# Start credit on the attention phase's cross-engine loop semaphores, with matching shifts in their waits

A Trainium2 kernel in raw Bass, reviewed for correctness before it was run.

## The reference

~~~python
import numpy as np
import jax
import jax.numpy as jnp
def _softmax(x, axis=-1):
    return jax.nn.softmax(x, axis=axis)
def _gelu(x):
    return jax.nn.gelu(x, approximate=True)
def _silu(x):
    return jax.nn.silu(x)
def _sigmoid(x):
    return jax.nn.sigmoid(x)
def _layernorm(x, axis=-1, eps=1e-05):
    m = jnp.mean(x, axis=axis, keepdims=True)
    v = jnp.var(x, axis=axis, keepdims=True)
    return (x - m) / jnp.sqrt(v + eps)
def _scatter_add(tgt, idx, src, axis=0):
    return tgt.at[idx].add(src)
def _segment_sum(src, seg, n):
    return jax.ops.segment_sum(src, seg, n)
kernel_name = 'mk_recurrent_d1_jaxref_r8_840321'
def setup_inputs(seed: int=0):
    np.random.seed(seed)
    _w = jnp.asarray
    def _L0_attn_setup():
        import jax, jax.numpy as jnp
        import numpy as np
        B, S, HID = (1, 256, 512)
        NH, NKV = (32, 8)
        HD = HID // NH
        GROUPS = NH // NKV
        ROPE_THETA = 10000.0
        def _rope_cos_sin(seq_len, head_dim, dtype=jnp.float32):
            inv_freq = 1.0 / ROPE_THETA ** (jnp.arange(0, head_dim, 2, dtype=jnp.float32) / head_dim)
            t = jnp.arange(seq_len, dtype=jnp.float32)
            freqs = jnp.outer(t, inv_freq)
            emb = jnp.concatenate([freqs, freqs], axis=-1)
            return (jnp.cos(emb).astype(dtype), jnp.sin(emb).astype(dtype))
        def _rotate_half(x):
            x1, x2 = jnp.split(x, 2, axis=-1)
            return jnp.concatenate([-x2, x1], axis=-1)
        def _apply_rope(x, cos, sin):
            return x * cos[None, None] + _rotate_half(x) * sin[None, None]
        key = jax.random.key(seed)
        k1, k2, k3, k4, k5 = jax.random.split(key, 5)
        return {'hidden_states': jax.random.normal(k1, (B, S, HID), jnp.float32), 'Wq': jax.random.normal(k2, (NH * HD, HID), jnp.float32) * 0.02, 'Wk': jax.random.normal(k3, (NKV * HD, HID), jnp.float32) * 0.02, 'Wv': jax.random.normal(k4, (NKV * HD, HID), jnp.float32) * 0.02, 'Wo': jax.random.normal(k5, (HID, NH * HD), jnp.float32) * 0.02}
    _L0_attn_in = _L0_attn_setup()
    def _L0_ffn_setup():
        import jax, jax.numpy as jnp
        import numpy as np
        TOP_K = 2
        SCALING = 32.0 / 64.0
        key = jax.random.key(seed)
        ks = jax.random.split(key, 6)
        Bsz, S, Din, Dout, R, E = (4, 256, 512, 512, 64, 16)
        x = jax.random.normal(ks[0], (Bsz, S, Din), dtype=jnp.float32)
        base_w = jax.random.normal(ks[1], (Dout, Din), dtype=jnp.float32) * 0.02
        base_b = jax.random.normal(ks[2], (Dout,), dtype=jnp.float32) * 0.02
        A = jax.random.normal(ks[3], (R, Din), dtype=jnp.float32) * (1.0 / np.sqrt(Din))
        B = jax.random.normal(ks[4], (E, Dout, R), dtype=jnp.float32) * 0.02
        router_w = jax.random.normal(ks[5], (E, Din), dtype=jnp.float32) * 0.02
        return {'x': x, 'base_w': base_w, 'base_b': base_b, 'A': A, 'B': B, 'router_w': router_w}
    _L0_ffn_in = _L0_ffn_setup()
    _d = {'L0_attn_hidden_states': _L0_attn_in['hidden_states'], 'L0_attn_Wq': _L0_attn_in['Wq'], 'L0_attn_Wk': _L0_attn_in['Wk'], 'L0_attn_Wv': _L0_attn_in['Wv'], 'L0_attn_Wo': _L0_attn_in['Wo'], 'L0_ffn_base_w': _L0_ffn_in['base_w'], 'L0_ffn_base_b': _L0_ffn_in['base_b'], 'L0_ffn_A': _L0_ffn_in['A'], 'L0_ffn_B': _L0_ffn_in['B'], 'L0_ffn_router_w': _L0_ffn_in['router_w']}
    _x0 = _d['L0_attn_hidden_states']
    _d['L0_attn_hidden_states'] = jax.random.normal(jax.random.fold_in(jax.random.key(seed), 1), (2, 1024, 512), dtype=_x0.dtype)
    del _x0
    return _d
def reference(L0_attn_hidden_states, L0_attn_Wq, L0_attn_Wk, L0_attn_Wv, L0_attn_Wo, L0_ffn_base_w, L0_ffn_base_b, L0_ffn_A, L0_ffn_B, L0_ffn_router_w):
    def _L0_attn_ref(hidden_states, Wq, Wk, Wv, Wo):
        import jax, jax.numpy as jnp
        import numpy as np
        B, S, HID = (1, 256, 512)
        NH, NKV = (32, 8)
        HD = HID // NH
        GROUPS = NH // NKV
        ROPE_THETA = 10000.0
        def _rope_cos_sin(seq_len, head_dim, dtype=jnp.float32):
            inv_freq = 1.0 / ROPE_THETA ** (jnp.arange(0, head_dim, 2, dtype=jnp.float32) / head_dim)
            t = jnp.arange(seq_len, dtype=jnp.float32)
            freqs = jnp.outer(t, inv_freq)
            emb = jnp.concatenate([freqs, freqs], axis=-1)
            return (jnp.cos(emb).astype(dtype), jnp.sin(emb).astype(dtype))
        def _rotate_half(x):
            x1, x2 = jnp.split(x, 2, axis=-1)
            return jnp.concatenate([-x2, x1], axis=-1)
        def _apply_rope(x, cos, sin):
            return x * cos[None, None] + _rotate_half(x) * sin[None, None]
        bsz, q_len, _ = hidden_states.shape
        q = (hidden_states @ Wq.T).reshape(bsz, q_len, NH, HD).transpose(0, 2, 1, 3)
        k = (hidden_states @ Wk.T).reshape(bsz, q_len, NKV, HD).transpose(0, 2, 1, 3)
        v = (hidden_states @ Wv.T).reshape(bsz, q_len, NKV, HD).transpose(0, 2, 1, 3)
        cos, sin = _rope_cos_sin(q_len, HD, hidden_states.dtype)
        q = _apply_rope(q, cos, sin)
        k = _apply_rope(k, cos, sin)
        k = jnp.repeat(k, GROUPS, axis=1)
        v = jnp.repeat(v, GROUPS, axis=1)
        scale = 1.0 / jnp.sqrt(jnp.asarray(HD, hidden_states.dtype))
        logits = jnp.einsum('bhqd,bhkd->bhqk', q, k) * scale
        causal = jnp.tril(jnp.ones((q_len, q_len), dtype=bool))
        logits = jnp.where(causal[None, None], logits, jnp.finfo(logits.dtype).min)
        attn = jax.nn.softmax(logits, axis=-1)
        out = jnp.einsum('bhqk,bhkd->bhqd', attn, v)
        out = out.transpose(0, 2, 1, 3).reshape(bsz, q_len, NH * HD)
        return out @ Wo.T
    def _L0_ffn_ref(x, base_w, base_b, A, B, router_w):
        import jax, jax.numpy as jnp
        import numpy as np
        TOP_K = 2
        SCALING = 32.0 / 64.0
        base_out = jnp.einsum('bsi,oi->bso', x, base_w) + base_b
        res_hidden = jnp.einsum('bsi,ri->bsr', x, A)
        logits = jnp.einsum('bsi,ei->bse', x, router_w)
        probs = jax.nn.softmax(logits, axis=-1)
        topw, topi = jax.lax.top_k(probs, TOP_K)
        topw = topw / (jnp.sum(topw, axis=-1, keepdims=True) + 1e-06)
        num_experts = B.shape[0]
        combine = jnp.sum(jax.nn.one_hot(topi, num_experts, dtype=x.dtype) * topw[..., None], axis=-2)
        delta = jnp.einsum('bse,bsr,eor->bso', combine, res_hidden, B)
        return base_out + delta * SCALING
    x = L0_attn_hidden_states
    xn = _layernorm(x, axis=-1)
    s = _L0_attn_ref(xn, L0_attn_Wq, L0_attn_Wk, L0_attn_Wv, L0_attn_Wo)
    g = _silu(_L0_ffn_ref(xn, L0_ffn_base_w, L0_ffn_base_b, L0_ffn_A, L0_ffn_B, L0_ffn_router_w))
    x = x + s * g
    return x
_drawn_inputs = setup_inputs
def setup_inputs(seed=0):
    import zlib
    import numpy as np
    out = dict(_drawn_inputs(seed))
    spreads = {}
    factors = {'L0_attn_Wq': 8.0,
     'L0_attn_Wk': 8.0,
     'L0_attn_Wv': 7.322,
     'L0_attn_Wo': 7.47,
     'L0_ffn_base_w': 8.0,
     'L0_ffn_base_b': 8.0,
     'L0_ffn_A': 8.0,
     'L0_ffn_B': 8.0,
     'L0_ffn_router_w': 8.0}
    for name, (base, spread) in spreads.items():
        noise = np.random.default_rng([zlib.crc32(name.encode()), seed]).standard_normal(out[name].shape)
        drawn = base * np.exp(spread * noise) if base else spread * noise
        out[name] = jnp.asarray(drawn.astype(out[name].dtype))
    for name, factor in factors.items():
        out[name] = (out[name] * factor).astype(out[name].dtype)
    return out
~~~

## The kernel before

This version passed the check below.

~~~python
from contextlib import ExitStack
import numpy as np
import concourse.bass as bass
from concourse import mybir
ALU = mybir.AluOpType
ACT = mybir.ActivationFunctionType
AX_X = mybir.AxisListType.X
F32 = mybir.dt.float32
BF16 = mybir.dt.bfloat16
P = 128
BANK = 512
BATCH, SEQ, HID = 2, 1024, 512
HEADS, KV_HEADS, HEAD_DIM = 32, 8, 16
HALF = HEAD_DIM // 2
GROUP = HEADS // KV_HEADS
RANK, EXPERTS = 64, 16
TOKENS = BATCH * SEQ
TILES = TOKENS // P
KC = HID // P
CHUNK = BANK
CHUNKS = TOKENS // CHUNK
CT = CHUNK // P
QT = SEQ // P
STEPS = BATCH * KV_HEADS
ZC = EXPERTS * RANK // P
MASKED = -1.0e38
SCALE = HEAD_DIM ** -0.5
LN_EPS = 1e-5
TOP_EPS = 1e-6
LORA_SCALING = 32.0 / 64.0
QUERY_PARTS = (0, 0, 0, 1, 1, 2)
KEY_PARTS = (0, 1, 2, 0, 1, 0)
TERMS = len(QUERY_PARTS) * HEAD_DIM
SHIFT_PARTS = 2
ROWS = TERMS + SHIFT_PARTS
POSITIONS = [(c, j, max(0, P * j - BANK * c)) for c in range(SEQ // BANK) for j in range((c + 1) * BANK // P)]
NPOS = len(POSITIONS)
LAST_OF_HALF = [max(v for v, p in enumerate(POSITIONS) if p[0] == c) for c in range(2)]
FIRST_OF_HALF = [min(v for v, p in enumerate(POSITIONS) if p[0] == c) for c in range(2)]
MAX_UNITS = [(i, h, k0, min(BANK, P * (i + 1) - k0), k0 + BANK >= P * (i + 1))
             for i in range(QT) for h in range(GROUP) for k0 in range(0, P * (i + 1), BANK)]
NMAX = len(MAX_UNITS)
MAX_AT = range(2, 10)
MAX_PER = NMAX // len(MAX_AT)
P_SLOTS = 3
S_CREDIT = 2
P_CREDIT = 3
def project(nc, T, DR):
    with ExitStack() as ctx:
        def sb(name, shape, dt=F32):
            return ctx.enter_context(nc.sbuf_tensor(name, shape, dt))
        def sem(name):
            return ctx.enter_context(nc.semaphore(name))
        ps = ctx.enter_context(nc.psum_tensor("prj_ps", [P, 8, BANK], F32))
        x = sb("x", [P, 2, CT, HID])
        xnT = sb("xnT", [P, 2, KC, CHUNK])
        wq = sb("wq", [P, KC, HID])
        wk = sb("wk", [P, KC, KV_HEADS * HEAD_DIM])
        wvr = sb("wvr", [P, KC, KV_HEADS * HEAD_DIM + EXPERTS])
        wa = sb("wa", [P, KC, P])
        cos = sb("cos", [P, SEQ])
        sin = sb("sin", [P, SEQ])
        stats = sb("stats", [P, CT, 6])
        mv = sb("mv", [P, CT, 2])
        std = sb("std", [P, CT])
        rstd = sb("rstd", [P, CT])
        prod = sb("prod", [P, 4, CHUNK])
        rot = sb("rot", [P, 2, 2, CHUNK])
        parts = sb("parts", [P, 2, 3, 2, CHUNK], BF16)
        spare = T["oT"][:, :, :].rearrange("p t n -> p (t n)")
        def take(*shape):
            nonlocal spare
            n = int(np.prod(shape))
            names = "abcd"[:len(shape)]
            v = spare[:, 0:n]
            spare = spare[:, n:]
            if len(shape) > 1:
                v = v.rearrange(f"p ({' '.join(names)}) -> p {' '.join(names)}", **dict(zip(names, shape)))
            return v
        rest = take(2, 2, CHUNK)
        logit = take(TILES, EXPERTS)
        rt = take(10, TILES, EXPERTS)
        rs = take(8, TILES)
        place = take(TILES, EXPERTS)
        combT = take(2, P)
        x_in = [sem(f"x_in{i}") for i in range(2)]
        w_in = sem("w_in")
        w2_in = sem("w2_in")
        rope_in = sem("rope_in")
        masks_made = sem("masks_made")
        ln_step = sem("ln_step")
        var_ready = sem("var_ready")
        std_ready = sem("std_ready")
        xn_ready = sem("xn_ready")
        tr_done = sem("tr_done")
        xt_ready = sem("xt_ready")
        xd_out = [sem(f"xd_out{i}") for i in range(2)]
        qk_proj = sem("qk_proj")
        rope_read = sem("rope_read")
        rope_add = sem("rope_add")
        hi_ready = sem("hi_ready")
        rest_ready = sem("rest_ready")
        mid_ready = sem("mid_ready")
        low_ready = sem("low_ready")
        parts_out = [sem(f"parts_out{i}") for i in range(2)]
        va_proj = sem("va_proj")
        va_read = sem("va_read")
        rt_step = sem("rt_step")
        shifted = sem("shifted")
        expd = sem("expd")
        comb_ready = sem("comb_ready")
        comb_tr = sem("comb_tr")
        comb_copied = sem("comb_copied")
        comb_out = sem("comb_out")
        NR = 3
        block = ctx.enter_context(nc.Block())
        def rot_rows(r):
            return P if r % NR < 2 else KV_HEADS * HALF
        @block.sync
        def _(sp):
            def load_x(ck):
                if ck >= 2:
                    sp.wait_ge(tr_done, ck - 1)
                sp.dma_start(x[:, ck % 2], DR["x"][CHUNK * ck:CHUNK * (ck + 1), :].rearrange(
                    "(t p) n -> p t n", p=P)).then_inc(x_in[ck % 2], 16)
            load_x(0)
            for dst, src in ((wq, "wq"), (wk, "wk"), (wvr, "wvr"), (wa, "wa")):
                sp.dma_start(dst[:, :, :], DR[src].rearrange("(c p) n -> p c n", p=P)).then_inc(w_in, 16)
            load_x(1)
            sp.dma_start(cos[:, :], DR["cos"]).then_inc(rope_in, 16)
            sp.dma_start(sin[:, :], DR["sin"]).then_inc(rope_in, 16)
            for dst, src in ((T["base"], "base"), (T["wB"], "wB"), (T["wo"], "wo")):
                sp.dma_start(dst[:, :, :], DR[src].rearrange("(c p) n -> p c n", p=P)).then_inc(w2_in, 16)
            sp.dma_start(T["bias"][:, :], DR["bias"].to_broadcast([P, HID])).then_inc(w2_in, 16)
            for ck in range(CHUNKS):
                b, off = divmod(ck * CHUNK, SEQ)
                sp.wait_ge(xt_ready, KC * (ck + 1))
                for t in range(CT):
                    sp.dma_start(DR["xn_tiles"][CT * ck + t],
                                 xnT[:, ck % 2, :, P * t:P * (t + 1)]).then_inc(xd_out[ck % 2], 16)
                if ck + 2 < CHUNKS:
                    load_x(ck + 2)
                for k in range(NR):
                    r = NR * ck + k
                    rows = rot_rows(r)
                    for part, ready in enumerate((hi_ready, mid_ready, low_ready)):
                        sp.wait_ge(ready, r + 1)
                        for o in range(2):
                            if k < 2:
                                dst = DR["q_parts"][part, b, 16 * k:16 * k + 16, HALF * o:HALF * (o + 1),
                                                    off:off + CHUNK]
                            else:
                                dst = DR["k_parts"][b, :, part, HALF * o:HALF * (o + 1), off:off + CHUNK]
                            sp.dma_start(dst, parts[0:rows, r % 2, part, o, :]).then_inc(parts_out[r % 2], 16)
            for half in range(2):
                sp.wait_ge(comb_copied, half + 1)
                sp.dma_start(DR["combine"][half * P:(half + 1) * P, :], combT[:, half, :]).then_inc(comb_out, 16)
            sp.wait_ge(comb_out, 32)
            sp.wait_ge(w2_in, 64)
            n0, n1 = (NR * CHUNKS + 1) // 2, NR * CHUNKS // 2
            sp.wait_ge(parts_out[0], 96 * n0)
            sp.wait_ge(parts_out[1], 96 * n1)
            for i in range(2):
                sp.wait_ge(xd_out[i], 16 * CT * CHUNKS // 2)
        @block.gpsimd
        def _(pool):
            ident, identb, seen, late = T["ident"], T["identb"], T["max_mask"], T["exp_mask"]
            pool.memset(ident[:, :], 0.0).then_inc(masks_made, 1)
            pool.memset(seen[:, :], 0.0).then_inc(masks_made, 1)
            pool.memset(late[:, :], 0.0).then_inc(masks_made, 1)
            pool.memset(rt[:, 9], 0.0).then_inc(masks_made, 1)
            pool.wait_ge(masks_made, 4)
            pool.affine_select(out=ident[:, :], in_=ident[:, :], compare_op=ALU.not_equal, fill=1.0, base=0,
                               pattern=[[-1, P]], channel_multiplier=1).then_inc(masks_made, 1)
            pool.affine_select(out=seen[:, BANK - P:BANK], in_=seen[:, BANK - P:BANK], compare_op=ALU.is_ge,
                               fill=MASKED, base=0, pattern=[[-1, P]], channel_multiplier=1).then_inc(masks_made, 1)
            pool.affine_select(out=late[:, :], in_=late[:, :], compare_op=ALU.is_ge, fill=MASKED, base=0,
                               pattern=[[1, P]], channel_multiplier=-1).then_inc(masks_made, 1)
            pool.iota(place[:, :, :], pattern=[[0, TILES], [-1, EXPERTS]], base=EXPERTS, channel_multiplier=0,
                      allow_small_or_imprecise_dtypes=True).then_inc(masks_made, 1)
            pool.wait_ge(masks_made, 5)
            pool.tensor_copy(identb[:, :], ident[:, :]).then_inc(masks_made, 1)
            for r in range(NR * CHUNKS):
                rows, s = rot_rows(r), r % 2
                pool.wait_ge(hi_ready, r + 1)
                if r >= 2:
                    pool.wait_ge(low_ready, r - 1)
                pool.tensor_tensor(rest[0:rows, s], rot[0:rows, s], parts[0:rows, s, 0],
                                   ALU.subtract).then_inc(rest_ready, 1)
                pool.wait_ge(mid_ready, r + 1)
                pool.wait_ge(rest_ready, r + 1)
                pool.tensor_tensor(parts[0:rows, s, 2], rest[0:rows, s], parts[0:rows, s, 1],
                                   ALU.subtract).then_inc(low_ready, 1)
        @block.tensor
        def _(pe):
            def product(out, lhsT, rhs):
                for c in range(KC):
                    ins = pe.matmul(out, lhsT(c), rhs(c), start=(c == 0), stop=(c == KC - 1))
                return ins
            pe.wait_ge(masks_made, 9)
            for ck in range(CHUNKS):
                s = ck % 2
                if ck:
                    pe.wait_ge(va_read, 3 * ck)
                    pe.wait_ge(rope_read, NR * ck)
                for t in range(CT):
                    pe.wait_ge(xn_ready, CT * ck + t + 1)
                    for c in range(KC):
                        ins = pe.transpose(ps[:, c, P * t:P * (t + 1)], x[:, s, t, P * c:P * (c + 1)],
                                           T["ident"][:, :])
                ins.then_inc(tr_done, 1)
                if ck == 0:
                    pe.wait_ge(w_in, 64)
                pe.wait_ge(xt_ready, KC * (ck + 1))
                for k in range(2):
                    if ck:
                        pe.wait_ge(rope_read, NR * (ck - 1) + k + 1)
                    for o in range(2):
                        ins = product(ps[:, 4 + 2 * k + o, :],
                                      lambda c: wq[:, c, P * (2 * k + o):P * (2 * k + o + 1)],
                                      lambda c: xnT[:, s, c, :])
                    ins.then_inc(qk_proj, 1)
                product(ps[:, 0, :], lambda c: wk[:, c, :], lambda c: xnT[:, s, c, :]).then_inc(qk_proj, 1)
                product(ps[:, 1, :], lambda c: wa[:, c, :], lambda c: xnT[:, s, c, :]).then_inc(va_proj, 1)
                W = KV_HEADS * HEAD_DIM + EXPERTS
                for t in range(CT):
                    ins = product(ps[:, 2 + t // 2, W * (t % 2):W * (t % 2 + 1)],
                                  lambda c: xnT[:, s, c, P * t:P * (t + 1)], lambda c: wvr[:, c, :])
                    if t % 2:
                        ins.then_inc(va_proj, 1)
            pe.wait_ge(comb_ready, 1)
            pe.wait_ge(va_read, 3 * CHUNKS)
            for half in range(2):
                ins = pe.transpose(ps[:, half, 0:P],
                                   rt[:, 8, 8 * half:8 * half + 8, :].rearrange("p t e -> p (t e)"), T["ident"][:, :])
            ins.then_inc(comb_tr, 1)
        @block.scalar
        def _(act):
            def root(ck):
                act.wait_ge(var_ready, ck + 1)
                if ck:
                    act.wait_ge(xn_ready, CT * ck)
                act.activation(std[:, :], mv[:, :, 1], ACT.Sqrt).then_inc(std_ready, 1)
            root(0)
            for ck in range(CHUNKS):
                s = ck % 2
                b, off = divmod(ck * CHUNK, SEQ)
                act.wait_ge(tr_done, ck + 1)
                if ck >= 2:
                    act.wait_ge(xd_out[s], 16 * CT * (ck // 2))
                for c in range(2):
                    act.copy(xnT[:, s, c, :], ps[:, c, :]).then_inc(xt_ready, 1)
                if ck + 1 < CHUNKS:
                    root(ck + 1)
                for k in range(NR):
                    r = NR * ck + k
                    rows, q = rot_rows(r), r % 2
                    act.wait_ge(rope_add, 2 * (r + 1))
                    if r >= 2:
                        act.wait_ge(parts_out[q], 96 * (r // 2))
                    act.copy(parts[0:rows, q, 0], rot[0:rows, q]).then_inc(hi_ready, 1)
                    act.wait_ge(rest_ready, r + 1)
                    act.copy(parts[0:rows, q, 1], rest[0:rows, q]).then_inc(mid_ready, 1)
                act.wait_ge(va_proj, 3 * ck + 1)
                act.copy(T["hT"][:, CHUNK * ck:CHUNK * (ck + 1)], ps[:, 1, :]).then_inc(va_read, 1)
                W, V = KV_HEADS * HEAD_DIM + EXPERTS, KV_HEADS * HEAD_DIM
                for d in range(2):
                    act.wait_ge(va_proj, 3 * ck + 2 + d)
                    pair = ps[:, 2 + d, 0:2 * W].rearrange("p (t n) -> p t n", t=2)
                    tile = off // P + 2 * d
                    for t in range(2):
                        ins = act.copy(T["v"][:, b, :, tile + t, :],
                                       pair[:, t, 0:V].rearrange("p (g d) -> p g d", g=KV_HEADS))
                    ins = act.copy(logit[:, CT * ck + 2 * d:CT * ck + 2 * d + 2, :], pair[:, :, V:W])
                    ins.then_inc(va_read, 1)
            act.wait_ge(shifted, 1)
            act.activation(rt[:, 1], rt[:, 0], ACT.Exp).then_inc(expd, 1)
            act.wait_ge(comb_tr, 1)
            for half in range(2):
                act.copy(combT[:, half, :], ps[:, half, 0:P]).then_inc(comb_copied, 1)
        @block.vector
        def _(dve):
            ln = [0]
            def norm_chunk(ck):
                s = ck % 2
                dve.wait_ge(x_in[s], 16 * (ck // 2 + 1))
                if ck:
                    dve.wait_ge(xn_ready, CT * ck)
                for t in range(CT):
                    dve.bn_stats(stats[:, t, :], x[:, s, t, :]).then_inc(ln_step, 1)
                ln[0] += CT
                dve.wait_ge(ln_step, ln[0])
                for t in range(CT):
                    dve.bn_aggr(mv[:, t, :], stats[:, t, :]).then_inc(ln_step, 1)
                ln[0] += CT
                dve.wait_ge(ln_step, ln[0])
                dve.tensor_scalar(mv[:, :, 1], mv[:, :, 1], LN_EPS, None, ALU.add).then_inc(var_ready, 1)
                dve.wait_ge(std_ready, ck + 1)
                dve.reciprocal(rstd[:, :], std[:, :]).then_inc(ln_step, 1)
                ln[0] += 1
                dve.wait_ge(ln_step, ln[0])
                for t in range(CT):
                    dve.tensor_scalar(x[:, s, t, :], x[:, s, t, :], mv[:, t, 0:1], rstd[:, t:t + 1],
                                      ALU.subtract, ALU.mult).then_inc(xn_ready, 1)
            norm_chunk(0)
            for ck in range(CHUNKS):
                s = ck % 2
                off = ck * CHUNK % SEQ
                dve.wait_ge(tr_done, ck + 1)
                if ck >= 2:
                    dve.wait_ge(xd_out[s], 16 * CT * (ck // 2))
                for c in range(2, KC):
                    dve.tensor_copy(xnT[:, s, c, :], ps[:, c, :]).then_inc(xt_ready, 1)
                if ck + 1 < CHUNKS:
                    norm_chunk(ck + 1)
                if ck == 0:
                    dve.wait_ge(rope_in, 32)
                for k in range(NR):
                    r = NR * ck + k
                    rows, q = rot_rows(r), r % 2
                    dve.wait_ge(qk_proj, r + 1)
                    if r:
                        dve.wait_ge(rope_add, 2 * r)
                    if k < 2:
                        first, second, lo = ps[:, 4 + 2 * k, :], ps[:, 5 + 2 * k, :], 0
                    else:
                        first, second, lo = ps[0:rows, 0, :], ps[rows:2 * rows, 0, :], rows
                    ct, st = cos[0:rows, off:off + CHUNK], sin[0:rows, off:off + CHUNK]
                    ct2, st2 = cos[lo:lo + rows, off:off + CHUNK], sin[lo:lo + rows, off:off + CHUNK]
                    dve.tensor_tensor(prod[0:rows, 0], first, ct, ALU.mult)
                    dve.tensor_tensor(prod[0:rows, 1], second, st2, ALU.mult)
                    dve.tensor_tensor(prod[0:rows, 2], second, ct2, ALU.mult)
                    dve.tensor_tensor(prod[0:rows, 3], first, st, ALU.mult).then_inc(rope_read, 1)
                    dve.wait_ge(rope_read, r + 1)
                    if r >= 2:
                        dve.wait_ge(rest_ready, r - 1)
                        dve.wait_ge(hi_ready, r - 1)
                    dve.tensor_tensor(rot[0:rows, q, 0], prod[0:rows, 0], prod[0:rows, 1],
                                      ALU.subtract).then_inc(rope_add, 1)
                    dve.tensor_tensor(rot[0:rows, q, 1], prod[0:rows, 2], prod[0:rows, 3],
                                      ALU.add).then_inc(rope_add, 1)
            steps = [0]
            def link(ins):
                steps[0] += 1
                ins.then_inc(rt_step, 1)
                dve.wait_ge(rt_step, steps[0])
            def wide(a):
                return a.unsqueeze(2).to_broadcast([P, TILES, EXPERTS])
            dve.wait_ge(va_read, 3 * CHUNKS)
            link(dve.tensor_reduce(rs[:, 0], logit[:, :, :], AX_X, ALU.max))
            dve.tensor_tensor(rt[:, 0], logit[:, :, :], wide(rs[:, 0]), ALU.subtract).then_inc(shifted, 1)
            dve.wait_ge(expd, 1)
            link(dve.tensor_reduce(rs[:, 1], rt[:, 1], AX_X, ALU.add))
            link(dve.reciprocal(rs[:, 2], rs[:, 1]))
            link(dve.tensor_tensor(rt[:, 2], rt[:, 1], wide(rs[:, 2]), ALU.mult))
            dve.wait_ge(masks_made, 9)
            for best, weights in ((0, 2), (1, 4)):
                link(dve.tensor_reduce(rs[:, 3 + best], rt[:, weights], AX_X, ALU.max))
                link(dve.tensor_tensor(rt[:, 5], rt[:, weights], wide(rs[:, 3 + best]), ALU.is_equal))
                link(dve.tensor_tensor(rt[:, 5], rt[:, 5], place[:, :, :], ALU.mult))
                link(dve.tensor_reduce(rs[:, 5], rt[:, 5], AX_X, ALU.max))
                link(dve.tensor_tensor(rt[:, 6 + best], rt[:, 5], wide(rs[:, 5]), ALU.is_equal))
                if best == 0:
                    link(dve.scalar_tensor_tensor(out=rt[:, 4], in0=rt[:, 6], scalar=-2.0, in1=rt[:, 2],
                                                  op0=ALU.mult, op1=ALU.add))
            link(dve.scalar_tensor_tensor(out=rs[:, 6], in0=rs[:, 3], scalar=TOP_EPS, in1=rs[:, 4],
                                          op0=ALU.add, op1=ALU.add))
            link(dve.reciprocal(rs[:, 7], rs[:, 6]))
            link(dve.tensor_tensor(rt[:, 6], rt[:, 6], rt[:, 7], ALU.add))
            link(dve.tensor_tensor(rt[:, 6], rt[:, 6], rt[:, 2], ALU.mult))
            dve.scalar_tensor_tensor(out=rt[:, 8], in0=rt[:, 6], scalar=LORA_SCALING, in1=wide(rs[:, 7]),
                                     op0=ALU.mult, op1=ALU.mult).then_inc(comb_ready, 1)
def attend(nc, T, DR):
    with ExitStack() as ctx:
        def sb(name, shape, dt=F32):
            return ctx.enter_context(nc.sbuf_tensor(name, shape, dt))
        def sem(name):
            return ctx.enter_context(nc.semaphore(name))
        score = ctx.enter_context(nc.psum_tensor("score", [P, 2, 2, BANK], F32))
        value = ctx.enter_context(nc.psum_tensor("value", [P, BANK], F32))
        rowmax = ctx.enter_context(nc.psum_tensor("rowmax", [P, 2, BANK], F32))
        ffn = ctx.enter_context(nc.psum_tensor("ffn", [P, BANK], F32))
        q = sb("q", [P, 2, GROUP, SEQ], BF16)
        k = sb("k", [P, 2, SEQ], BF16)
        prob = sb("prob", [P, P_SLOTS, GROUP, BANK])
        vg = sb("vg", [P, 2, QT, 2 * HEAD_DIM])
        xt = sb("xt", [P, 2, KC, P])
        cb = sb("cb", [P, 2, ZC, P])
        z = sb("z", [P, 2, ZC, P])
        heads = sb("heads", [P, 2, BANK])
        raw = sb("raw", [P, SEQ])
        total = sb("total", [P, SEQ])
        inv = sb("inv", [P, SEQ])
        max_lo = sb("max_lo", [P, GROUP, QT // 2])
        max_hi = sb("max_hi", [P, GROUP, QT])
        shift = sb("shift", [GROUP * QT, SHIFT_PARTS, P], BF16)
        stack_in = [sem(f"stack_in{i}") for i in range(2)]
        stack_free = sem("stack_free")
        ones_made = sem("ones_made")
        passed = sem("passed")
        passed_sp = sem("passed_sp")
        xt_in = [sem(f"xt_in{i}") for i in range(2)]
        cb_in = [sem(f"cb_in{i}") for i in range(2)]
        shift_in = sem("shift_in")
        max_ready = sem("max_ready")
        max_read = sem("max_read")
        max_done = sem("max_done")
        max_tr = sem("max_tr")
        shift_hi = sem("shift_hi")
        shift_split = sem("shift_split")
        qk_ready = sem("qk_ready")
        exp_done = sem("exp_done")
        pv_done = sem("pv_done")
        vg_ready = sem("vg_ready")
        z_ready = sem("z_ready")
        ffn_done = sem("ffn_done")
        ffn_read = sem("ffn_read")
        heads_ready = sem("heads_ready")
        heads_in = [sem(f"heads_in{i}") for i in range(2)]
        inv_ready = sem("inv_ready")
        norm_done = sem("norm_done")
        block = ctx.enter_context(nc.Block())
        def steps(eng, body):
            with eng.Fori(0, STEPS // 2 - 1) as t:
                for par in range(2):
                    body(t, par, True, True)
            for par in range(2):
                body(STEPS // 2 - 1, par, par == 0, False)
        @block.sync
        def _(sp):
            def load_stack(g, par):
                for n, part in ((3, 0), (2, 1), (1, 2)):
                    row = QUERY_PARTS.index(part) * HEAD_DIM
                    for i in range(n):
                        sp.dma_start(q[row + 16 * i:row + 16 * i + 16, par],
                                     DR["q_parts_g"][part, bass.ds(g, 1)].rearrange("g h d s -> (g d) h s"))\
                            .then_inc(stack_in[par], 16)
                for n, row in ((3, 0), (2, 3), (1, 5)):
                    sp.dma_start(k[16 * row:16 * (row + n), par],
                                 DR["k_parts_g"][bass.ds(g, 1), 0:n].rearrange("g n d s -> (g n d) s"))\
                        .then_inc(stack_in[par], 16)
            def load_ffn(g, par):
                sp.dma_start(xt[:, par], DR["xn_tiles"][bass.ds(g, 1)].rearrange("g p c n -> (g p) c n"))\
                    .then_inc(xt_in[par], 16)
                for e in range(2):
                    src = DR["combine_t"][bass.ds(g, 1), :, e, :].to_broadcast([P // 2, ZC, P])
                    sp.dma_start(cb[P // 2 * e:P // 2 * (e + 1), par], src).then_inc(cb_in[par], 16)
            def send_shift(g, par):
                sp.wait_ge(shift_split, g + 1)
                for i in range(SHIFT_PARTS):
                    sp.dma_start(q[TERMS + i:TERMS + i + 1, par], shift[:, i, :]).then_inc(shift_in, 16)
            def send_heads(t, par, c):
                n = 2 * t + par
                sp.wait_ge(heads_ready, 2 * n + c + 1)
                rows = GROUP * HEAD_DIM
                for i, dst in enumerate((raw, total)):
                    for h in range(GROUP):
                        sp.dma_start(dst[rows * par + 16 * h:rows * par + 16 * h + 16, BANK * c:BANK * (c + 1)],
                                     heads[32 * h + 16 * i:32 * h + 16 * i + 16, c, :]).then_inc(heads_in[c], 16)
            load_stack(0, 0)
            load_ffn(0, 0)
            load_stack(1, 1)
            send_shift(0, 0)
            def body(t, par, more, more2):
                n = 2 * t + par
                if more:
                    sp.wait_ge(ffn_done, n)
                    sp.wait_ge(z_ready, n)
                    sp.sem_inc(passed_sp, 1)
                    load_ffn(n + 1, 1 - par)
                sp.wait_ge(norm_done, t)
                send_heads(t, par, 0)
                if more:
                    send_shift(n + 1, 1 - par)
                if more2:
                    sp.wait_ge(stack_free, n + 1)
                    sp.sem_inc(passed_sp, 1)
                    load_stack(n + 2, par)
                send_heads(t, par, 1)
            steps(sp, body)
            sp.wait_ge(norm_done, STEPS // 2)
        @block.tensor
        def _(pe):
            def maxima(g, lo, hi, first=False):
                par = maxima.par
                for m in range(lo, hi):
                    i, h, k0, w, _ = MAX_UNITS[m]
                    if not (first and m < 2):
                        pe.wait_ge(max_read, NMAX * g + m - 1)
                    if m == 0 and not first:
                        pe.wait_ge(shift_split, g)
                    pe.matmul(rowmax[:, m % 2, 0:w], q[0:TERMS, par, h, P * i:P * (i + 1)],
                              k[0:TERMS, par, k0:k0 + w], start=True, stop=True).then_inc(max_ready, 1)
            def transpose_maxima(g):
                pe.wait_ge(max_done, g + 1)
                pe.transpose(rowmax[0:GROUP * QT, 0, 0:P], max_hi[:, :, :].rearrange("p h i -> p (h i)"),
                             T["ident"][:, :]).then_inc(max_tr, 1)
            def values(n, par, v):
                c, j, q0 = POSITIONS[v]
                pe.wait_ge(exp_done, 2 * NPOS * n + 2 * v + 2 + S_CREDIT)
                if v == 0:
                    pe.wait_ge(vg_ready, n + 1)
                if v in FIRST_OF_HALF:
                    pe.wait_ge(heads_ready, 2 * n + c)
                for h in range(GROUP):
                    ins = pe.matmul(value[32 * h:32 * h + 32, q0:BANK], vg[:, par, j, :],
                                    prob[:, v % P_SLOTS, h, 0:BANK - q0],
                                    start=(v in FIRST_OF_HALF), stop=(v in LAST_OF_HALF))
                ins.then_inc(pv_done, 1)
            def feed_forward(t, par, lo, hi):
                n = 2 * t + par
                for i in range(lo, hi):
                    if i == 0:
                        pe.wait_ge(ffn_read, n)
                        pe.wait_ge(xt_in[par], 16 * (t + 1))
                    if i == KC:
                        pe.wait_ge(z_ready, n + 1)
                    lhsT, rhs = (xt[:, par, i, :], T["base"][:, i, :]) if i < KC else \
                        (z[:, par, i - KC, :], T["wB"][:, i - KC, :])
                    ins = pe.matmul(ffn[:, :], lhsT, rhs, start=(i == 0), stop=(i == KC + ZC - 1))
                if hi == KC + ZC:
                    ins.then_inc(ffn_done, 1)
            def body(t, par, more, more2):
                n = 2 * t + par
                pe.wait_ge(shift_in, 16 * SHIFT_PARTS * (n + 1))
                maxima.par = 1 - par
                for v, (c, j, q0) in enumerate(POSITIONS):
                    w = BANK - q0
                    for pair in range(2):
                        u = 2 * v + pair
                        pe.wait_ge(exp_done, 2 * NPOS * n + u - 1 + S_CREDIT)
                        for hh in range(2):
                            diagonal = P * j >= BANK * c
                            ins = pe.matmul(score[:, u % 2, hh, 0:w], k[0:ROWS, par, P * j:P * (j + 1)],
                                            q[0:ROWS, par, 2 * pair + hh, BANK * c + q0:BANK * (c + 1)],
                                            start=True, stop=not diagonal)
                            if v == NPOS - 1 and u == 2 * NPOS - 1 and hh == 1:
                                ins.then_inc(stack_free, 1)
                            if diagonal:
                                ins = pe.matmul(score[:, u % 2, hh, 0:P], T["identb"][:, :], T["exp_mask"][:, :],
                                                start=False, stop=True)
                        ins.then_inc(qk_ready, 1)
                    if v:
                        values(n, par, v - 1)
                    if more and v in MAX_AT:
                        if v == MAX_AT[0]:
                            nxt = t + par
                            pe.wait_ge(stack_in[1 - par], 144 * (nxt + 1))
                        maxima(n + 1, MAX_PER * (v - MAX_AT[0]), MAX_PER * (v - MAX_AT[0] + 1))
                    if v < 2:
                        feed_forward(t, par, 2 * v, 2 * v + 2)
                    if v == NPOS - 2:
                        if more:
                            transpose_maxima(n + 1)
                        feed_forward(t, par, 4, 8)
                    if v == NPOS - 1:
                        feed_forward(t, par, 8, 12)
                values(n, par, NPOS - 1)
            maxima.par = 0
            pe.wait_ge(ones_made, 3)
            pe.wait_ge(stack_in[0], 144)
            maxima(0, 0, NMAX, first=True)
            transpose_maxima(0)
            steps(pe, body)
        @block.scalar
        def _(act):
            def copy_heads(n, c):
                act.wait_ge(pv_done, NPOS * n + LAST_OF_HALF[c] + 1 + P_CREDIT)
                act.wait_ge(heads_in[c], 128 * n)
                act.copy(heads[:, c, :], value[:, :]).then_inc(heads_ready, 1)
            def body(t, par, more, more2):
                n = 2 * t + par
                for v, (c, j, q0) in enumerate(POSITIONS):
                    w = BANK - q0
                    for pair in range(2):
                        u = 2 * v + pair
                        act.wait_ge(qk_ready, 2 * NPOS * n + u + 1)
                        if pair == 0:
                            act.wait_ge(pv_done, NPOS * n + v - 2 + P_CREDIT)
                        act.activation(prob[:, v % P_SLOTS, 2 * pair:2 * pair + 2, 0:w],
                                       score[:, u % 2, :, 0:w], ACT.Exp, scale=SCALE).then_inc(exp_done, 1)
                    if v == FIRST_OF_HALF[1]:
                        copy_heads(n, 0)
                copy_heads(n, 1)
            steps(act, body)
        @block.gpsimd
        def _(pool):
            pool.memset(vg[:, :, :, :], 1.0).then_inc(ones_made, 1)
            pool.wait_ge(ones_made, 1)
            pool.memset(q[TERMS:P, :, :, :], 1.0).then_inc(ones_made, 1)
            pool.wait_ge(ones_made, 2)
            pool.memset(k[TERMS:P, :, :], 1.0).then_inc(ones_made, 1)
            pool.sem_inc(exp_done, S_CREDIT)
            pool.sem_inc(pv_done, P_CREDIT)
            pool.wait_ge(ones_made, 3)
            def prepare(g, par, t_in):
                pool.tensor_copy(vg[:, par, :, 0:HEAD_DIM], T["v_g"][:, bass.ds(g, 1)].rearrange(
                    "p g t d -> p (g t) d")).then_inc(vg_ready, 1)
                pool.wait_ge(cb_in[par], 32 * (t_in + 1))
                pool.tensor_tensor(z[:, par], T["hT"][:, bass.ts(g, P)].unsqueeze(1).to_broadcast([P, ZC, P]),
                                   cb[:, par], ALU.mult).then_inc(z_ready, 1)
            prepare(0, 0, 0)
            def body(t, par, more, more2):
                n = 2 * t + par
                if more:
                    pool.wait_ge(pv_done, NPOS * n + P_CREDIT)
                    pool.wait_ge(ffn_done, n)
                    prepare(n + 1, 1 - par, t + par)
                if par:
                    pool.wait_ge(inv_ready, t + 1)
                    pool.tensor_tensor(T["oT"][:, bass.ds(t, 1)].rearrange("p t n -> p (t n)"), raw[:, :], inv[:, :], ALU.mult).then_inc(norm_done, 1)
            steps(pool, body)
        @block.vector
        def _(dve):
            def maxima(g):
                for m, (i, h, k0, w, last) in enumerate(MAX_UNITS):
                    dve.wait_ge(max_ready, NMAX * g + m + 1)
                    if last:
                        dve.sem_inc(passed, 1)
                    s = rowmax[:, m % 2, 0:w]
                    if last:
                        ins = dve.tensor_tensor_reduce(s, s, T["max_mask"][:, BANK - w:BANK], 1.0, MASKED,
                                                       ALU.add, ALU.max, max_hi[:, h, i:i + 1])
                    else:
                        ins = dve.tensor_reduce(max_lo[:, h, i - QT // 2:i - QT // 2 + 1], s, AX_X, ALU.max)
                    ins.then_inc(max_read, 1)
                dve.wait_ge(max_read, NMAX * (g + 1))
                hi = max_hi[:, :, QT // 2:QT]
                dve.tensor_tensor(hi, hi, max_lo[:, :, :], ALU.max).then_inc(max_done, 1)
                dve.wait_ge(max_tr, g + 1)
                dve.wait_ge(shift_in, 16 * SHIFT_PARTS * g)
                m = rowmax[0:GROUP * QT, 0, 0:P]
                dve.tensor_scalar(shift[:, 0, :], m, -1.0, None, ALU.mult).then_inc(shift_hi, 1)
                dve.wait_ge(shift_hi, g + 1)
                dve.scalar_tensor_tensor(out=shift[:, 1, :], in0=m, scalar=-1.0, in1=shift[:, 0, :],
                                         op0=ALU.mult, op1=ALU.subtract).then_inc(shift_split, 1)
            def body(t, par, more, more2):
                n = 2 * t + par
                if more:
                    maxima(n + 1)
                dve.wait_ge(ffn_done, n + 1)
                y = T["y"][:, bass.ds(n, 1)].rearrange("p t n -> p (t n)")
                dve.tensor_tensor(y, ffn[:, :], T["bias"][:, :], ALU.add).then_inc(ffn_read, 1)
                if par:
                    for c in range(2):
                        dve.wait_ge(heads_in[c], 128 * (n + 1))
                    dve.wait_ge(norm_done, t)
                    dve.reciprocal(inv[:, :], total[:, :]).then_inc(inv_ready, 1)
            maxima(0)
            steps(dve, body)
def finish(nc, T, DR, out):
    NB = 4
    with ExitStack() as ctx:
        def sb(name, shape, dt=F32):
            return ctx.enter_context(nc.sbuf_tensor(name, shape, dt))
        def sem(name):
            return ctx.enter_context(nc.semaphore(name))
        ps = ctx.enter_context(nc.psum_tensor("out_ps", [P, NB, BANK], F32))
        xr = sb("xr", [P, TILES, HID])
        res = sb("res", [P, NB, HID])
        gated = sb("gated", [P, 2, HID])
        xr_in = sem("xr_in")
        attn_ready = sem("attn_ready")
        gate_ready = sem("gate_ready")
        gate_used = sem("gate_used")
        res_ready = sem("res_ready")
        res_out = [sem(f"res_out{i}") for i in range(NB)]
        block = ctx.enter_context(nc.Block())
        @block.sync
        def _(sp):
            sp.dma_start(xr[:, :, :], DR["x"].rearrange("(t p) n -> p t n", p=P)).then_inc(xr_in, 16)
            for t in range(TILES):
                sp.wait_ge(res_ready, t + 1)
                sp.dma_start(out[P * t:P * (t + 1), :], res[:, t % NB, :]).then_inc(res_out[t % NB], 16)
            for i in range(NB):
                sp.wait_ge(res_out[i], 16 * (TILES // NB))
        @block.tensor
        def _(pe):
            for t in range(TILES):
                if t >= NB:
                    pe.wait_ge(gate_used, t - NB + 1)
                b, tile = divmod(t, QT)
                for c in range(KC):
                    ins = pe.matmul(ps[:, t % NB, :], T["oT"][:, KC * b + c, P * tile:P * (tile + 1)],
                                    T["wo"][:, c, :], start=(c == 0), stop=(c == KC - 1))
                ins.then_inc(attn_ready, 1)
        @block.scalar
        def _(act):
            for t in range(TILES):
                act.activation(T["y"][:, t, :], T["y"][:, t, :], ACT.Silu).then_inc(gate_ready, 1)
        @block.vector
        def _(dve):
            dve.wait_ge(xr_in, 16)
            for t in range(TILES):
                dve.wait_ge(attn_ready, t + 1)
                dve.wait_ge(gate_ready, t + 1)
                if t >= 2:
                    dve.wait_ge(res_ready, t - 1)
                dve.tensor_tensor(gated[:, t % 2, :], ps[:, t % NB, :], T["y"][:, t, :], ALU.mult)\
                    .then_inc(gate_used, 1)
                dve.wait_ge(gate_used, t + 1)
                if t >= NB:
                    dve.wait_ge(res_out[t % NB], 16 * (t // NB))
                dve.tensor_tensor(res[:, t % NB, :], gated[:, t % 2, :], xr[:, t, :], ALU.add)\
                    .then_inc(res_ready, 1)
def build(nc, ins, out):
    DR = dict(ins)
    QSZ = [3, BATCH, HEADS, HEAD_DIM, SEQ]
    KSZ = [BATCH, KV_HEADS, 3, HEAD_DIM, SEQ]
    DR["q_parts"] = nc.dram_tensor("q_parts", QSZ, BF16, kind="Internal").ap()
    DR["k_parts"] = nc.dram_tensor("k_parts", KSZ, BF16, kind="Internal").ap()
    DR["xn_tiles"] = nc.dram_tensor("xn_tiles", [TILES, P, KC, P], F32, kind="Internal").ap()
    DR["combine"] = nc.dram_tensor("combine", [TILES * EXPERTS, P], F32, kind="Internal").ap()
    DR["q_parts_g"] = DR["q_parts"].rearrange("n b (g h) d s -> n (b g) h d s", h=GROUP)
    DR["k_parts_g"] = DR["k_parts"].rearrange("b g n d s -> (b g) n d s")
    DR["combine_t"] = DR["combine"].rearrange("(t j e) n -> t j e n", t=TILES, e=2)
    with ExitStack() as ctx:
        def sb(name, shape, dt=F32):
            return ctx.enter_context(nc.sbuf_tensor(name, shape, dt))
        T = {
            "ident": sb("ident", [P, P]),
            "identb": sb("identb", [P, P], BF16),
            "max_mask": sb("max_mask", [P, BANK]),
            "exp_mask": sb("exp_mask", [P, P], BF16),
            "base": sb("base", [P, KC, HID]),
            "wB": sb("wB", [P, ZC, HID]),
            "wo": sb("wo", [P, KC, HID]),
            "bias": sb("bias", [P, HID]),
            "v": sb("v", [P, BATCH, KV_HEADS, QT, HEAD_DIM]),
            "hT": sb("hT", [P, TOKENS]),
            "y": sb("y", [P, TILES, HID]),
            "oT": sb("oT", [P, STEPS // 2, SEQ]),
        }
        T["v_g"] = T["v"][:, :, :, :, :].rearrange("p b g t d -> p (b g) t d")
        project(nc, T, DR)
        attend(nc, T, DR)
        finish(nc, T, DR, out)
def kernel(**inputs):
    import numpy as np
    import concourse.bacc as bacc
    from concourse.bass_utils import run_bass_kernel_spmd
    x = np.asarray(inputs["L0_attn_hidden_states"])
    wq, wk, wv, wo = (np.asarray(inputs["L0_attn_" + n]) for n in ("Wq", "Wk", "Wv", "Wo"))
    base, bias, A, B, router = (np.asarray(inputs["L0_ffn_" + n]) for n in ("base_w", "base_b", "A", "B", "router_w"))
    q_rows = wq.reshape(2, HEADS // 2, 2, HALF, HID).transpose(0, 2, 1, 3, 4).reshape(HID, HID)
    k_rows = wk.reshape(KV_HEADS, 2, HALF, HID).transpose(1, 0, 2, 3).reshape(KV_HEADS * HEAD_DIM, HID)
    freq = np.float32(1.0) / np.float32(10000.0) ** (
        np.arange(0, HEAD_DIM, 2, dtype=np.float32) / np.float32(HEAD_DIM))
    angle = np.outer(np.arange(SEQ, dtype=np.float32), freq).T
    arrays = {
        "x": x.reshape(TOKENS, HID),
        "wq": q_rows.T, "wk": k_rows.T,
        "wvr": np.concatenate([wv.T, router.T], axis=1),
        "wa": np.concatenate([A.T, A.T], axis=1),
        "base": base.T,
        "wB": B.transpose(0, 2, 1).reshape(EXPERTS * RANK, HID),
        "wo": wo.T, "bias": bias.reshape(1, HID),
        "cos": np.tile(np.cos(angle), (P // HALF, 1)),
        "sin": np.tile(np.sin(angle), (P // HALF, 1)),
    }
    nc = bacc.Bacc("TRN2", target_bir_lowering=False, num_devices=1)
    feeds, ins = {}, {}
    for name, a in arrays.items():
        a = np.ascontiguousarray(a)
        feeds[f"in_{name}"] = a
        ins[name] = nc.dram_tensor(f"in_{name}", a.shape, mybir.dt.from_np(a.dtype), kind="ExternalInput").ap()
    out = nc.dram_tensor("out", (TOKENS, HID), F32, kind="ExternalOutput").ap()
    build(nc, ins, out)
    r = run_bass_kernel_spmd(nc, [feeds], core_ids=[0])
    return r.results[0]["out"].reshape(BATCH, SEQ, HID)
~~~

## The change

Several waits in the attention loops have a threshold of zero on the first trip, because they guard the reuse of something that has no earlier user. The change gives those semaphores an initial count of `START`, issued once by the Pool engine next to the existing `S_CREDIT` and `P_CREDIT`, and raises every wait on them by the same amount. Every wait on them in the loops then has a positive threshold, and the relation between producers and consumers stays as it was.

~~~diff
--- before.py
+++ after.py
@@ -43,8 +43,9 @@
 MAX_AT = range(2, 10)
 MAX_PER = NMAX // len(MAX_AT)
 P_SLOTS = 3
 S_CREDIT = 2
+START = 1
 P_CREDIT = 3
 def project(nc, T, DR):
     with ExitStack() as ctx:
         def sb(name, shape, dt=F32):
@@ -450,9 +451,9 @@
                 for i in range(SHIFT_PARTS):
                     sp.dma_start(q[TERMS + i:TERMS + i + 1, par], shift[:, i, :]).then_inc(shift_in, 16)
             def send_heads(t, par, c):
                 n = 2 * t + par
-                sp.wait_ge(heads_ready, 2 * n + c + 1)
+                sp.wait_ge(heads_ready, 2 * n + c + 1 + START)
                 rows = GROUP * HEAD_DIM
                 for i, dst in enumerate((raw, total)):
                     for h in range(GROUP):
                         sp.dma_start(dst[rows * par + 16 * h:rows * par + 16 * h + 16, BANK * c:BANK * (c + 1)],
@@ -463,13 +464,13 @@
             send_shift(0, 0)
             def body(t, par, more, more2):
                 n = 2 * t + par
                 if more:
-                    sp.wait_ge(ffn_done, n)
-                    sp.wait_ge(z_ready, n)
+                    sp.wait_ge(ffn_done, n + START)
+                    sp.wait_ge(z_ready, n + START)
                     sp.sem_inc(passed_sp, 1)
                     load_ffn(n + 1, 1 - par)
-                sp.wait_ge(norm_done, t)
+                sp.wait_ge(norm_done, t + START)
                 send_heads(t, par, 0)
                 if more:
                     send_shift(n + 1, 1 - par)
                 if more2:
@@ -477,9 +478,9 @@
                     sp.sem_inc(passed_sp, 1)
                     load_stack(n + 2, par)
                 send_heads(t, par, 1)
             steps(sp, body)
-            sp.wait_ge(norm_done, STEPS // 2)
+            sp.wait_ge(norm_done, STEPS // 2 + START)
         @block.tensor
         def _(pe):
             def maxima(g, lo, hi, first=False):
                 par = maxima.par
@@ -500,9 +501,9 @@
                 pe.wait_ge(exp_done, 2 * NPOS * n + 2 * v + 2 + S_CREDIT)
                 if v == 0:
                     pe.wait_ge(vg_ready, n + 1)
                 if v in FIRST_OF_HALF:
-                    pe.wait_ge(heads_ready, 2 * n + c)
+                    pe.wait_ge(heads_ready, 2 * n + c + START)
                 for h in range(GROUP):
                     ins = pe.matmul(value[32 * h:32 * h + 32, q0:BANK], vg[:, par, j, :],
                                     prob[:, v % P_SLOTS, h, 0:BANK - q0],
                                     start=(v in FIRST_OF_HALF), stop=(v in LAST_OF_HALF))
@@ -510,12 +511,12 @@
             def feed_forward(t, par, lo, hi):
                 n = 2 * t + par
                 for i in range(lo, hi):
                     if i == 0:
-                        pe.wait_ge(ffn_read, n)
+                        pe.wait_ge(ffn_read, n + START)
                         pe.wait_ge(xt_in[par], 16 * (t + 1))
                     if i == KC:
-                        pe.wait_ge(z_ready, n + 1)
+                        pe.wait_ge(z_ready, n + 1 + START)
                     lhsT, rhs = (xt[:, par, i, :], T["base"][:, i, :]) if i < KC else \
                         (z[:, par, i - KC, :], T["wB"][:, i - KC, :])
                     ins = pe.matmul(ffn[:, :], lhsT, rhs, start=(i == 0), stop=(i == KC + ZC - 1))
                 if hi == KC + ZC:
@@ -565,9 +566,9 @@
         @block.scalar
         def _(act):
             def copy_heads(n, c):
                 act.wait_ge(pv_done, NPOS * n + LAST_OF_HALF[c] + 1 + P_CREDIT)
-                act.wait_ge(heads_in[c], 128 * n)
+                act.wait_ge(heads_in[c], 128 * n + START)
                 act.copy(heads[:, c, :], value[:, :]).then_inc(heads_ready, 1)
             def body(t, par, more, more2):
                 n = 2 * t + par
                 for v, (c, j, q0) in enumerate(POSITIONS):
@@ -591,8 +592,10 @@
             pool.wait_ge(ones_made, 2)
             pool.memset(k[TERMS:P, :, :], 1.0).then_inc(ones_made, 1)
             pool.sem_inc(exp_done, S_CREDIT)
             pool.sem_inc(pv_done, P_CREDIT)
+            for s in (ffn_done, ffn_read, z_ready, heads_ready, norm_done, *heads_in):
+                pool.sem_inc(s, START)
             pool.wait_ge(ones_made, 3)
             def prepare(g, par, t_in):
                 pool.tensor_copy(vg[:, par, :, 0:HEAD_DIM], T["v_g"][:, bass.ds(g, 1)].rearrange(
                     "p g t d -> p (g t) d")).then_inc(vg_ready, 1)
@@ -603,9 +606,9 @@
             def body(t, par, more, more2):
                 n = 2 * t + par
                 if more:
                     pool.wait_ge(pv_done, NPOS * n + P_CREDIT)
-                    pool.wait_ge(ffn_done, n)
+                    pool.wait_ge(ffn_done, n + START)
                     prepare(n + 1, 1 - par, t + par)
                 if par:
                     pool.wait_ge(inv_ready, t + 1)
                     pool.tensor_tensor(T["oT"][:, bass.ds(t, 1)].rearrange("p t n -> p (t n)"), raw[:, :], inv[:, :], ALU.mult).then_inc(norm_done, 1)
@@ -637,15 +640,15 @@
             def body(t, par, more, more2):
                 n = 2 * t + par
                 if more:
                     maxima(n + 1)
-                dve.wait_ge(ffn_done, n + 1)
+                dve.wait_ge(ffn_done, n + 1 + START)
                 y = T["y"][:, bass.ds(n, 1)].rearrange("p t n -> p (t n)")
                 dve.tensor_tensor(y, ffn[:, :], T["bias"][:, :], ALU.add).then_inc(ffn_read, 1)
                 if par:
                     for c in range(2):
-                        dve.wait_ge(heads_in[c], 128 * (n + 1))
-                    dve.wait_ge(norm_done, t)
+                        dve.wait_ge(heads_in[c], 128 * (n + 1) + START)
+                    dve.wait_ge(norm_done, t + START)
                     dve.reciprocal(inv[:, :], total[:, :]).then_inc(inv_ready, 1)
             maxima(0)
             steps(dve, body)
 def finish(nc, T, DR, out):
~~~

## The check

The check is the build for the chip, then a run in the instruction-level simulator with its race detector on. The run must end, and the outputs must be finite and agree with the reference within bounds. The ways it can end:

A. it passes
B. a data race: two accesses to the same memory (SBUF, PSUM or DRAM) that nothing orders, a PSUM bank conflict among them
C. a semaphore race: a wait that different increments can meet, or an increment or clear that is not ordered with a wait and can change what the wait sees
D. deadlock or hang: instructions wait on each other for ever, whether the build finds the cycle, the simulator stops, or the run times out
E. NaN or inf turns up in an output or on the way
F. wrong values: finite, but they differ from the reference by more than the check allows
G. a read of memory that was never written or still holds another tile's data, or an access out of bounds
H. the build refuses the kernel: no space, an operand or instruction that the hardware rules do not allow, or a check of the builder such as low-precision accumulation
I. the chip stops the program with an error

## The review, before the run

The change touches only `attend`. No address, shape, dtype or arithmetic moves, so the risk lies in semaphore counts and in who can meet a wait.

**Completeness of the shift.** Seven semaphores get +1: `ffn_done, ffn_read, z_ready, heads_ready, norm_done, *heads_in`. Their waits are:
- `ffn_done`: SP `n + START`, Pool `n + START`, DVE `n + 1 + START`.
- `ffn_read`: PE `n + START`.
- `z_ready`: SP `n + START`, PE `n + 1 + START`.
- `heads_ready`: SP `2 * n + c + 1 + START`, PE `2 * n + c + START`.
- `norm_done`: SP `t + START`, DVE `t + START`, and SP's closing `STEPS // 2 + START`.
- `heads_in`: ACT `128 * n + START`, DVE `128 * (n + 1) + START`.

No wait on these names is left unshifted. A missed one would have let a consumer through one event early.

**Totals.** `norm_done` gets 1 + 8 = 9 and the last wait is 9. `ffn_done` and `z_ready` each end at 17 and the largest wait is 17. `heads_ready` ends at 33 and the largest wait is 2·15 + 1 + 1 + 1 = 33. Each `heads_in[c]` gets eight DMAs of 16 per step, so 1 + 16·128 = 2049, which DVE's last wait asks for.

**Can another increment stand in for the credit?** Each semaphore now has the Pool credit beside its real producer.
- `ffn_done`: PE's first increment follows its `ffn_read >= 1`. Only Pool can supply that, because DVE increments `ffn_read` only after `ffn_done >= 2`. Pool issues the `ffn_done` credit before the `ffn_read` credit, so the credit comes first.
- `heads_ready`: ACT's first copy waits for `heads_in[0] >= 1`, and Pool issues that credit after the `heads_ready` credit.
- `z_ready` and `norm_done`: Pool is both creditor and producer. The credits precede `prepare(0, 0, 0)` and the loop in its program.
- `heads_in[c]`: the first DMA on it needs SP's `heads_ready` at 2 + c, which needs the ACT copy for that c. That copy already waited for `heads_in[c] >= 1`.

So a credit is always the first increment. The existing credits on `exp_done` and `pv_done` already follow this pattern.

**Least trust: `heads_in`.** It mixes a +1 from Pool with DMA increments of 16. The Trainium skill's DMA page advises a dedicated DMA semaphore that is zero at first use, with waits on multiples of 16. An explicit check of that advice would refuse this code.

The arithmetic is sound, however. At ACT's wait for 129 exactly 129 increments can exist, because step 1's DMAs for that half follow this copy. At DVE's wait for 257 exactly 257 can exist, because SP's next `send_heads` waits for `norm_done >= t + 1 + START`, which follows DVE's `inv_ready`. No partial DMA count can pass either wait.

**Deadlock.** Pool reaches the credits after its own three memsets, with waits only on `ones_made` 1 and 2, which it raises itself. Nothing upstream depends on another engine, so the first-trip waits for 1 are always met. Later waits keep their old relative slack.

**Data ordering.** Every threshold minus its credit equals the old threshold, so `xt`, `z`, `heads`, `raw`, `total`, `inv`, the `ffn` bank and the `value` bank keep their old orderings. The credits may fire before the memset of `k` has finished, but PE still waits for `ones_made >= 3`.

**Build.** `n + START` and `128 * n + START` have the form of the existing `NPOS * n + P_CREDIT`. `t + START` adds one small register expression. Register pressure is a minor worry.

**Numerics and uninitialised reads.** Unchanged.

A 0.87, B 0.01, C 0.05, D 0.02, E 0.005, F 0.01, G 0.005, H 0.025, I 0.005

Forecast: A.

## The result

The version passed the check.

## Which parts matter

Each of these was run through the same check:

- the change without its part at lines 454 to 471 (from `sp.wait_ge(heads_ready, 2 * n + c + 1)`) of the kernel before: read memory that it had not written, or went out of bounds ("RuntimeError: Attempt to read data for sbuf tensor heads (id: 40) accessed memory that's potentially conflicting with /   - rot (line 52, ")
- the change without its part at lines 514 to 569 (from `pe.wait_ge(ffn_read, n)`) of the kernel before: failed with a data race ("RaceCondition: Single-core race (core 0) / READ(z) without proper synchronization with prior op WRITE(z) which is Pool instruction #43, but this READ is only synchronized with Pool instructions through #42. / Prior Instruction I-3132 :  PL TensorTensor wait:S[cb_in0]>=32 out=[dt.float32@z_set:[[2048, 128], [1, 1024]]] in=[dt.float32@hT_set:[[2048, 128], [0, 8], [1, 128]], dt.float32@cb_set:[[2048, 128], [1, 1024]]] op=AluOpType.mult  update:S[z_ready]++1")

## Why

The old thresholds and the new ones differ by a constant that Pool pays once, before its own loop:

`for s in (ffn_done, ffn_read, z_ready, heads_ready, norm_done, *heads_in):`
`pool.sem_inc(s, START)`

The diff raises every wait on these seven semaphores by `START`. Each wait therefore still needs the same number of real events as in the kernel before, which passed. Two runs, each with the credits kept and a group of shifts left out, show that the credits are not safe without the shifts.

**`heads`, written by ACT and read by SP's DMAs.** `sp.wait_ge(heads_ready, 2 * n + c + 1 + START)` asks for 2 at n = 0, c = 0: one credit and one real copy. With the old threshold of 1, the credit alone satisfies it, and SP reads `heads` before `act.copy(heads[:, c, :], value[:, :])`.

The run without the part at lines 454 to 471 failed with a read of `heads` "potentially conflicting with" `rot`, a tensor of the earlier phase. That part also holds SP's shifts on `ffn_done`, `z_ready` and `norm_done`. Each of those left out alone was not run.

**`z`, written by Pool and read by PE.** `pe.wait_ge(z_ready, n + 1 + START)` asks for 2 at n = 0: the credit and the product in `prepare(0, 0, 0)`. With the old threshold of 1 the credit opens it.

The run without the part at lines 514 to 569 reported exactly this race. The unsynchronised write waits for `S[cb_in0]>=32`. Only `prepare(0, 0, 0)` has that threshold, because the loop's calls on `cb_in[0]` pass `t + 1` and so ask for at least 64. The shifts on `ffn_read` and on ACT's `heads_in` were in the same part and were not tried alone.

**`heads_in`, where a +1 meets DMA increments of 16.** Each step sends eight DMAs per half, so 128 per step. ACT's `act.wait_ge(heads_in[c], 128 * n + START)` asks for 129 at n = 1. At that moment only step 0's DMAs for that half can have run, since step 1's wait for this very copy.

DVE's wait at n = 1 is 257 = 1 + 2·128. The next DMAs on that semaphore stand behind SP's `norm_done` wait, which needs DVE's `inv_ready` first. At both waits all increments that can exist are required, so a part-finished DMA cannot open them.

**The credits come first.** For `z_ready` and `norm_done`, Pool is both payer and producer, and pays before `prepare(0, 0, 0)`. PE's first `ffn_done` follows its wait for `ffn_read` at 1, which Pool pays after `ffn_done`. ACT's first copy of each half follows its `heads_in[c]` credit, which Pool pays after `heads_ready`.

**No cycle.** In `attend`, before the credits, Pool waits only for `ones_made` at 1 and 2, which its own memsets raise. Leaving out the credit loop would be a different slip. In code order, PE waits for `ffn_read` at `i == 0`, then raises `ffn_done` after its last matmul. DVE waits for `ffn_done` and raises `ffn_read` afterwards. With no credit PE would wait for DVE and DVE for PE (not run).

The check did not need the credits and shifts together: the kernel before passed with first-trip thresholds of zero. The shifts on Pool and DVE, PE's shift on `heads_ready` and SP's closing wait were not left out in any run shown.

## On a chip

The pass does not show how a chip treats `heads_in`, a DMA semaphore that stands at 1 before its first DMA and is waited on at 128·n + 1; the Trainium skill's "DMA: Bandwidth & Descriptors" page calls for a dedicated semaphore that must be 0 at first DMA use and for waits on multiples of 16, and this code departs from both. By the counts in the code every DMA that a threshold counts must still complete in full before that wait opens, but no chip run is shown.

## The review in hindsight

The forecast was right. The deciding step was the list of every wait on the seven names, closed by "Every threshold minus its credit equals the old threshold". The sentence "A missed one would have let a consumer through one event early" is what the two runs with parts left out show, once on `heads` and once on `z`.

The worry about `heads_in` was worked out with 129 and 257 and rightly did not turn the forecast away from A. The argument that each credit precedes the first real increment was made per semaphore from program order, which is one place where a semaphore race could have arisen.

One small gap: the totals leave out `ffn_read`. It ends at 1 + 16 = 17 against a largest wait of 16 at n = 15, so nothing depended on it.

## What to carry to other kernels

When a semaphore is given an initial count, list every wait on it on every engine and check that threshold minus credit equals the old threshold. An unshifted wait can open one event early, and where its threshold is no more than the credit, the credit alone opens it; the runs here ended in a read of unwritten `heads` and in a race on `z`. Keep such a credit off a DMA semaphore, which by the DMA page of the skill must be 0 at first DMA use. Where one is found there all the same, check also that a part-finished DMA cannot open any wait on it, because the same page says an intermediate value does not tell which bytes have landed.
